# A change to a kernel

A Trainium2 kernel in Tile for eight cores. Each change is traced through the code before it is run; then its result is given, and at the end why.

## The inputs

From the reference program:

~~~python
kernel_name = 'mk_sandwich_d1_jaxref_r8_87afa9'
~~~

The reference program's inputs, by name, type and shape, before any split over the cores:

~~~text
L0_attn_x: bfloat16 [8, 1024, 128]
L0_attn_Wq: bfloat16 [128, 512]
L0_attn_Wk: bfloat16 [128, 512]
L0_attn_Wv: bfloat16 [128, 512]
L0_attn_Wa: bfloat16 [128, 512]
L0_attn_ba: bfloat16 [512]
L0_attn_Wo: bfloat16 [512, 128]
L0_attn_gamma: bfloat16 [128]
L0_attn_beta: bfloat16 [128]
L0_ffn_gate_w: bfloat16 [8, 128]
L0_ffn_w_gate: bfloat16 [8, 128, 176]
L0_ffn_w_up: bfloat16 [8, 128, 176]
L0_ffn_w_down: bfloat16 [8, 176, 128]
L0_ffn_sw_gate: bfloat16 [128, 352]
L0_ffn_sw_up: bfloat16 [128, 352]
L0_ffn_sw_down: bfloat16 [352, 128]
~~~

## The kernel

This version passes the check below.

~~~python
from contextlib import ExitStack
import concourse.bass as bass
import concourse.tile as tile
from concourse import mybir
BF = mybir.dt.bfloat16
F32 = mybir.dt.float32
FH = mybir.dt.float16
ALU = mybir.AluOpType
ACT = mybir.ActivationFunctionType
AX = mybir.AxisListType
PE = mybir.EngineType.PE
T = 1024
D = 128
DH = 64
NC = 8
E = 8
LN_EPS = 1e-5
GROUP = [list(range(8))]
ROWS = [128, 128, 96] + [128] * 8 + [112] * 4
def input_shard_spec():
    return {"L0_attn_x": (("core_a", "core_b", "hbm"), None, None)}
def kernel(tc, ins, outs):
    nc = tc.nc
    out = outs[0]
    V, S, G, P = nc.vector, nc.scalar, nc.gpsimd, nc.tensor
    def bc(ap, shape):
        return ap.broadcast_to(shape)
    with (
        tc.sbuf_pool(name="const", bufs=1) as cst,
        tc.sbuf_pool(name="work", bufs=1) as wk,
        tc.psum_pool(name="ps", bufs=1) as ps,
        ExitStack() as stack,
    ):
        wide = [stack.enter_context(tc.psum_pool(name="wide", bufs=1))]
        def big(name, dtype=F32, shape=None):
            return wide[0].tile(shape or [128, 1024], dtype, name=name, tag="big", bufs=3)
        def single(name, tag, dtype=F32, shape=None):
            return wide[0].tile(shape or [128, 512], dtype, name=name, tag=tag, bufs=3)
        def small(name, dtype=F32, shape=None):
            return ps.tile(shape or [128, 512], dtype, name=name, tag="small", bufs=2)
        x = cst.tile([128, NC, D], BF, name="x")
        gam = cst.tile([128, 1], BF, name="gam")
        bet = cst.tile([128, 1], BF, name="bet")
        wz = cst.tile([128, 512], BF, name="wz")
        bap = cst.tile([128, 512], BF, name="bap")
        ws = {n: cst.tile([128, 512], BF, name=n) for n in ("Wa", "Wk", "Wq", "Wv")}
        wo = cst.tile([128, 4, 128], BF, name="wo")
        gw = cst.tile([E, D], BF, name="gw")
        wg = cst.tile([128, 15, 128], BF, name="wg")
        wu = cst.tile([128, 15, 128], BF, name="wu")
        wd = cst.tile([128, 15, 128], BF, name="wd")
        def load_inputs():
            V.memset(wz[:], 0.0)
            V.memset(bap[:], 0.0)
            xsrc = ins["L0_attn_x"][0, :, :].rearrange("(h p c) d -> p h c d", h=2, p=128)
            nc.sync.dma_start(out=x[:, 0:4, :], in_=xsrc[:, 0, :, :])
            nc.scalar.dma_start(out=x[:, 4:8, :], in_=xsrc[:, 1, :, :])
            nc.sync.dma_start(out=gam[:], in_=ins["L0_attn_gamma"][:].unsqueeze(1))
            nc.sync.dma_start(out=bet[:], in_=ins["L0_attn_beta"][:].unsqueeze(1))
            nc.sync.dma_start(out=ws["Wa"][:], in_=ins["L0_attn_Wa"][:, :])
            nc.sync.dma_start(out=bap[0:1, :], in_=ins["L0_attn_ba"][:].unsqueeze(0))
            for n in ("Wk", "Wq", "Wv"):
                nc.sync.dma_start(out=ws[n][:], in_=ins["L0_attn_" + n][:, :])
            nc.sync.dma_start(out=wo[:], in_=ins["L0_attn_Wo"][:, :].rearrange("(h p) d -> p h d", p=128))
            nc.sync.dma_start(out=gw[:], in_=ins["L0_ffn_gate_w"][:, :])
        def load_ffn():
            for w, sn, en in ((wg, "sw_gate", "w_gate"), (wu, "sw_up", "w_up")):
                s_ = ins["L0_ffn_" + sn]
                e_ = ins["L0_ffn_" + en].rearrange("e d f -> d e f")
                nc.sync.dma_start(out=w[:, 0:2, :], in_=s_[:, 0:256].rearrange("d (a f) -> d a f", a=2))
                nc.sync.dma_start(out=w[:, 2, 0:96], in_=s_[:, 256:352])
                nc.sync.dma_start(out=w[:, 3:11, :], in_=e_[:, :, 0:128])
                lo = ins["L0_ffn_" + en].rearrange("(q b) d f -> d b q f", b=2)
                nc.sync.dma_start(out=w[:, 11:15, 0:48], in_=lo[:, 0, :, 128:176])
                nc.sync.dma_start(out=w[:, 11:15, 64:112], in_=lo[:, 1, :, 128:176])
            sd = ins["L0_ffn_sw_down"]
            ed = ins["L0_ffn_w_down"].rearrange("e f d -> f e d")
            nc.sync.dma_start(out=wd[:, 0:2, :], in_=sd[0:256, :].rearrange("(a f) d -> f a d", a=2))
            nc.sync.dma_start(out=wd[0:96, 2, :], in_=sd[256:352, :])
            nc.sync.dma_start(out=wd[:, 3:11, :], in_=ed[0:128, :, :])
            ld = ins["L0_ffn_w_down"].rearrange("(q b) f d -> f b q d", b=2)
            nc.sync.dma_start(out=wd[0:48, 11:15, :], in_=ld[128:176, 0, :, :])
            nc.sync.dma_start(out=wd[64:112, 11:15, :], in_=ld[128:176, 1, :, :])
        ident = cst.tile([128, 128], BF, name="ident")
        idh = cst.tile([128, 128], FH, name="idh")
        nidh = cst.tile([128, 128], FH, name="nidh")
        tri = cst.tile([128, 128], BF, name="tri")
        trc = cst.tile([128, 128], BF, name="trc")
        row0 = cst.tile([128, 128], BF, name="row0")
        ones2 = cst.tile([128, 2], BF, name="ones2")
        mhalf = cst.tile([128, 8], F32, name="mhalf")
        epsc = cst.tile([128, 1], F32, name="epsc")
        gamf = cst.tile([128, 1], F32, name="gamf")
        betf = cst.tile([128, 1], F32, name="betf")
        def constants():
            G.memset(ident[:], 0.0)
            G.affine_select(out=ident[:], in_=ident[:], compare_op=ALU.not_equal, fill=1.0, base=0,
                            pattern=[[-1, 128]], channel_multiplier=1)
            G.memset(tri[:], 1.0)
            G.affine_select(out=tri[:], in_=tri[:], compare_op=ALU.is_ge, fill=0.0, base=0,
                            pattern=[[1, 128]], channel_multiplier=-1)
            V.memset(mhalf[:], -0.5)
            V.memset(ones2[:], 0.0)
            V.memset(ones2[0:64, 0:1], 1.0)
            V.memset(ones2[64:128, 1:2], 1.0)
            V.memset(row0[:], 0.0)
            V.memset(row0[0:1, :], 1.0)
            V.memset(epsc[:], LN_EPS)
            V.tensor_copy(idh[:], ident[:])
            V.tensor_scalar(out=nidh[:], in0=ident[:], scalar1=-0.5, scalar2=None, op0=ALU.mult)
        def late_constants():
            V.tensor_copy(trc[:], tri[:])
            V.tensor_scalar(out=trc[0:64, :], in0=tri[0:64, :], scalar1=-1.0, scalar2=None, op0=ALU.add)
            G.memset(wg[:, 11:15, 48:64], 0.0)
            G.memset(wu[:, 11:15, 48:64], 0.0)
            G.memset(wd[32:64, 11:15, :], 0.0)
            G.memset(wd[96:128, 2, :], 0.0)
            G.memset(wd[96:128, 11:15, :], 0.0)
        st = wk.tile([128, NC, 6], F32, name="st")
        mv = wk.tile([128, NC, 2], F32, name="mv")
        ve = wk.tile([128, 2, NC], F32, name="ve")
        rs = wk.tile([128, 2, NC], F32, name="rs")
        nb = wk.tile([128, NC], F32, name="nb")
        xc = wk.tile([128, NC, D], F32, name="xc")
        z = wk.tile([128, NC, D], FH, name="z")
        xa = wk.tile([128, NC, D], FH, name="xa")
        xnT = wk.tile([128, T], FH, name="xnT")
        sp = wk.tile([128, NC, 512], BF, name="sp")
        nrm = wk.tile([128, NC, 8], F32, name="nrm")
        lnr = wk.tile([128, NC, 8], FH, name="lnr")
        Sb = wk.tile([128, 4, DH, NC - 1], FH, name="Sb")
        oT = wk.tile([128, 4, T], FH, name="oT")
        ss = wk.tile([128, 3, NC], F32, name="ss")
        rr = wk.tile([128, 3, NC], F32, name="rr")
        x1c = wk.tile([128, NC, D], F32, name="x1c")
        x1 = wk.tile([128, NC, D], F32, name="x1")
        hb = wk.tile([128, NC, D], FH, name="hb")
        hT = wk.tile([128, T], FH, name="hT")
        junk = wk.tile([128, 128], F32, name="junk")
        cw = wk.tile([128, NC, E], BF, name="cw")
        cT = wk.tile([E, T], BF, name="cT")
        cd = nc.dram_tensor("cdram", [E, T], BF)
        cb = wk.tile([128, E, T], BF, name="cb")
        woc = cst.tile([128, 4, 128], FH, name="woc")
        wdc = cst.tile([128, 15, 128], BF, name="wdc")
        gwT = cst.tile([128, E], BF, name="gwT")
        res = [wk.tile([128, 4, D], BF, name=f"res{h}") for h in range(2)]
        allr = [wk.tile([128, 8, 4, D], BF, name=f"allr{h}") for h in range(2)]
        def ln_stats(j):
            for c in (2 * j, 2 * j + 1):
                V.bn_stats(out=st[:, c, :], in_=x[:, c, :])
        def ln_rs(j):
            sl = slice(2 * j, 2 * j + 2)
            for c in (2 * j, 2 * j + 1):
                V.bn_aggr(out=mv[:, c, :], in_=st[:, c, :])
            V.tensor_scalar(out=ve[:, 0, sl], in0=mv[:, sl, 1], scalar1=1.0 + LN_EPS, scalar2=LN_EPS * LN_EPS,
                            op0=ALU.mult, op1=ALU.add)
            G.tensor_tensor(out=rs[:, 0, sl], in0=ve[:, 0, sl], in1=mhalf[:, 0:2], op=ALU.pow)
        def ln_nb(j):
            sl = slice(2 * j, 2 * j + 2)
            V.scalar_tensor_tensor(out=nb[:, sl], in0=mv[:, sl, 0], scalar=-1.0, in1=rs[:, 0, sl], op0=ALU.mult, op1=ALU.mult)
        def ln_z(c, on_act):
            if on_act:
                S.activation(out=z[:, c, :], in_=x[:, c, :], func=ACT.Identity, scale=rs[:, 0, c:c + 1], bias=nb[:, c:c + 1])
            else:
                V.tensor_scalar(out=z[:, c, :], in0=x[:, c, :], scalar1=mv[:, c, 0:1], scalar2=rs[:, 0, c:c + 1],
                                op0=ALU.subtract, op1=ALU.mult)
        def ln_t(zp, c):
            P.transpose(zp[:, (c % 4) * 128:(c % 4 + 1) * 128], z[:, c, :], idh[:])
        def ln_evac(zp, h, j, on_act):
            o = xnT[:, h * 512:(h + 1) * 512].rearrange("d (p c) -> d c p", c=4)[:, 2 * j:2 * j + 2, :]
            i = zp[:, 256 * j:256 * j + 256].rearrange("d (c p) -> d c p", c=2)
            if on_act:
                S.activation(out=o, in_=i, func=ACT.Identity, scale=gamf[:], bias=betf[:])
            else:
                V.tensor_scalar(out=o, in0=i, scalar1=gamf[:], scalar2=betf[:], op0=ALU.mult, op1=ALU.add)
        def gates(c):
            ap_ = big("aps", shape=[128, 2, 512])
            for i in range(2):
                P.matmul(ap_[:, i, :], xnT[:, (c + i) * 128:(c + i + 1) * 128], ws["Wa"][:], start=True, stop=False)
                P.matmul(ap_[:, i, :], row0[:], bap[:], start=False, stop=True)
            S.activation(out=sp[:, c:c + 2, :], in_=ap_[:], func=ACT.Softplus, scale=-1.0)
        def proj(w, hp, name):
            t = big(name)
            for i in range(2):
                P.matmul(t[:, i * 512:(i + 1) * 512], ws[w][:, hp * 128:(hp + 1) * 128], xnT[:, i * 512:(i + 1) * 512],
                         start=True, stop=True)
            return t
        sq = [wk.tile([128, T], BF, name=f"sq{hp}", tag="sq", bufs=4) for hp in range(4)]
        def ksquare(hp, on_act):
            kp = proj("Wk", hp, "kn")
            if on_act:
                S.activation(out=sq[hp][:], in_=kp[:], func=ACT.Square)
            else:
                kc = wk.tile([128, T], BF, name="kc")
                V.tensor_copy(kc[:], kp[:])
                V.tensor_tensor(out=sq[hp][:], in0=kc[:], in1=kc[:], op=ALU.mult)
        nps = []
        def norm_sums(hp):
            if hp == 0:
                nps.append(small("nps")[:, 0:64].rearrange("p (c n) -> p c n", c=NC))
            for c in range(NC):
                P.matmul(nps[0][:, c, 2 * hp:2 * hp + 2], sq[hp][:, c * 128:(c + 1) * 128], ones2[:], start=True, stop=True,
                         skip_group_check=True)
        def norms():
            V.tensor_scalar(out=nrm[:], in0=nps[0], scalar1=1e-24, scalar2=None, op0=ALU.max)
            S.activation(out=lnr[:], in_=nrm[:], func=ACT.Ln)
        qt = [wk.tile([128, T], BF, name=f"qt{hp}") for hp in range(4)]
        kt = [wk.tile([128, T], BF, name=f"kt{hp}") for hp in range(4)]
        vv = [wk.tile([128, NC, 2, DH], FH, name=f"v{hp}") for hp in range(4)]
        Dg = wk.tile([128, 4, NC], F32, name="Dg")
        l1s, lbs, eqs, eks, kTs = {}, {}, {}, {}, {}
        def decay_sum(hp):
            l1s[hp] = big("l1")
            for c in range(NC):
                P.matmul(l1s[hp][:, c * 128:(c + 1) * 128], sp[:, c, hp * 128:(hp + 1) * 128], trc[:], start=(c % 4 == 0), stop=False,
                         skip_group_check=True)
        def norm_spread(hp, eng):
            lbs[hp] = wk.tile([128, NC, 2, DH], FH, name="lb", tag="sq", bufs=4)
            eng.tensor_copy(lbs[hp][:], bc(lnr[:, :, 2 * hp:2 * hp + 2].unsqueeze(3), [128, NC, 2, DH]))
        def decay_q(hp):
            eqs[hp] = wk.tile([128, T], F32, name="eq", bufs=2)
            S.activation(out=eqs[hp][:], in_=l1s[hp][:], func=ACT.Exp, scale=-1.0)
        def decay_acc(hp):
            for c in range(NC):
                P.matmul(l1s[hp][:, c * 128:(c + 1) * 128], lbs[hp][:, c, :, :], nidh[:], start=False, stop=True,
                         skip_group_check=True)
        def decay_k(hp):
            eks[hp] = wk.tile([128, T], F32, name="ek", bufs=2)
            S.activation(out=eks[hp][:], in_=l1s[hp][:], func=ACT.Exp)
        gps = []
        def chunk_decay_mm():
            gp = small("gp")[:, 0:32].rearrange("p (h c) -> p h c", h=4)
            gps.append(gp)
            for hp in range(4):
                hs = slice(hp * 128, (hp + 1) * 128)
                for c in range(NC):
                    P.matmul(gp[:, hp, c:c + 1], sp[:, c, hs], ones2[:, 0:1], start=True, stop=(c == 0), skip_group_check=True)
                    if c > 0:
                        P.matmul(gp[:, hp, c:c + 1], sp[:, c - 1, hs], ones2[:, 1:2], start=False, stop=True, skip_group_check=True)
        def chunk_decay():
            S.activation(out=Dg[:], in_=gps[0], func=ACT.Exp, scale=-1.0)
            G.memset(Dg[:, :, 0:1], 0.0)
        qps = {}
        def q_mm(hp):
            qps[hp] = proj("Wq", hp, "qp")
        def q_dve(hp):
            V.tensor_tensor(out=qt[hp][:], in0=qps[hp][:], in1=eqs[hp][:], op=ALU.mult)
        kps = {}
        def k_mm(hp):
            kps[hp] = proj("Wk", hp, "kp")
        def k_dve(hp):
            V.tensor_tensor(out=kt[hp][:], in0=kps[hp][:], in1=eks[hp][:], op=ALU.mult)
        def vproj(hp):
            hs = slice(hp * 128, (hp + 1) * 128)
            vp = big("vp", shape=[128, NC, 2, DH])
            for c in range(NC):
                P.matmul(vp[:, c, :, :], xnT[:, c * 128:(c + 1) * 128], ws["Wv"][:, hs], start=True, stop=True)
            S.activation(out=vv[hp][:], in_=vp[:], func=ACT.Copy)
        def ktrans(hp):
            tp = small("tp", BF, [128, NC, 128])
            for c in range(NC):
                P.transpose(tp[:, c, :], kt[hp][:, c * 128:(c + 1) * 128], ident[:])
            kTs[hp] = wk.tile([128, NC, 128], BF, name="ktT", bufs=2)
            S.activation(out=kTs[hp][:], in_=tp[:], func=ACT.Copy)
        Dbs = {}
        def spread_decay(hp):
            Dbs[hp] = wk.tile([128, DH, NC - 1], F32, name="Db", bufs=4)
            G.tensor_copy(Dbs[hp][:], bc(Dg[:, hp, 0:NC - 1].unsqueeze(1), [128, DH, NC - 1]))
        def states(hp):
            Db = Dbs[hp]
            up = small("up", shape=[128, DH, NC - 1])
            for c in range(NC - 1):
                for e in range(2):
                    P.matmul(up[64 * e:64 * e + 64, :, c], kTs[hp][:, c, 64 * e:64 * e + 64], vv[hp][:, c, e, :],
                             start=True, stop=True, skip_group_check=True)
            Sh = wk.tile([128, DH, NC - 1], F32, name="Sh", bufs=2)
            V.tensor_tensor_scan(out=Sh[:].rearrange("p i c -> p (i c)"), data0=Db[:].rearrange("p i c -> p (i c)"),
                                 data1=up[:].rearrange("p i c -> p (i c)"), initial=0.0, op0=ALU.mult, op1=ALU.add)
            for a, b in ((0, 3), (3, 7)):
                G.tensor_tensor(out=Sb[:, hp, :, a:b], in0=Sh[:, :, a:b],
                                in1=bc(Dg[:, hp, a + 1:b + 1].unsqueeze(1), [128, DH, b - a]), op=ALU.mult)
        Ats = {}
        def scores(hp, h, pool_mask=False):
            sc = big("sc", shape=[128, 2, 4, 128])
            for i in range(4):
                c = 4 * h + i
                for e in range(2):
                    P.matmul(sc[:, e, i, :], kt[hp][64 * e:64 * e + 64, c * 128:(c + 1) * 128],
                             qt[hp][64 * e:64 * e + 64, c * 128:(c + 1) * 128], start=True, stop=True)
            At = wk.tile([128, 2, 4, 128], FH, name="At", bufs=4)
            Ats[hp, h] = At
            a8, s8 = At[:].rearrange("p e c t -> p (e c) t"), sc[:].rearrange("p e c t -> p (e c) t")
            if pool_mask:
                Af = wk.tile([128, 8, 128], F32, name="Af")
                S.activation(out=Af[:], in_=s8, func=ACT.Copy)
                G.affine_select(out=a8, in_=Af[:], compare_op=ALU.is_ge, fill=0.0, base=0, pattern=[[0, 8], [1, 128]],
                                channel_multiplier=-1)
            else:
                V.tensor_tensor(out=a8, in0=s8, in1=bc(tri[:].unsqueeze(1), [128, 8, 128]), op=ALU.mult)
        def outputs(hp, h):
            op_, At = small("op", shape=[128, 4, 128]), Ats[hp, h]
            first = [True, True]
            for i in range(4):
                c = 4 * h + i
                for e in range(2):
                    P.matmul(op_[64 * e:64 * e + 64, i, :], vv[hp][:, c, e, :], At[:, e, i, :],
                             start=first[e], stop=(c == 0), skip_group_check=True)
                    first[e] = False
            for c in range(max(1, 4 * h), 4 * h + 4):
                for e in range(2):
                    P.matmul(op_[64 * e:64 * e + 64, c % 4, :], Sb[64 * e:64 * e + 64, hp, :, c - 1],
                             qt[hp][64 * e:64 * e + 64, c * 128:(c + 1) * 128],
                             start=False, stop=True, skip_group_check=True)
            S.activation(out=oT[:, hp, h * 512:(h + 1) * 512], in_=op_[:], func=ACT.Copy)
        wm = wk.tile([128, 19], F32, name="wm")
        def row_means(src, a, b, o):
            V.tensor_reduce(out=wm[:, o + a:o + b], in_=src[:, a:b, :], axis=AX.X, op=ALU.add)
        tsum = wk.tile([128, 11, 64], F32, name="tsum")
        def row_means_pool():
            G.tensor_tensor(out=tsum[:], in0=wd[:, 4:15, 0:64], in1=wd[:, 4:15, 64:128], op=ALU.add)
            w = 32
            while w > 1:
                G.tensor_tensor(out=tsum[:, :, 0:w], in0=tsum[:, :, 0:w], in1=tsum[:, :, w:2 * w], op=ALU.add)
                w //= 2
            G.tensor_tensor(out=wm[:, 8:19].unsqueeze(2), in0=tsum[:, :, 0:1], in1=tsum[:, :, 1:2], op=ALU.add)
        def center(dst, src, a, b, o):
            G.tensor_scalar(out=wm[:, o + a:o + b], in0=wm[:, o + a:o + b], scalar1=1.0 / D, scalar2=None, op0=ALU.mult)
            G.tensor_tensor(out=dst[:, a:b, :], in0=src[:, a:b, :], in1=bc(wm[:, o + a:o + b].unsqueeze(2), [128, b - a, 128]),
                            op=ALU.subtract)
        def residuals():
            G.tensor_scalar(out=ve[:, 1, :], in0=mv[:, :, 1], scalar1=LN_EPS, scalar2=None, op0=ALU.add)
            G.tensor_tensor(out=rs[:, 1, :], in0=ve[:, 1, :], in1=mhalf[:], op=ALU.pow)
            G.tensor_tensor(out=xc[:], in0=x[:], in1=bc(mv[:, :, 0:1], [128, NC, D]), op=ALU.subtract)
            G.tensor_tensor(out=xa[:], in0=xc[:], in1=bc(rs[:, 1, :].unsqueeze(2), [128, NC, D]), op=ALU.mult)
        def rsq(k, h):
            sl = slice(4 * h, 4 * h + 4)
            if k < 2 and h == 0:
                S.activation(out=ss[:, k, sl], in_=ss[:, k, sl], func=ACT.Ln, bias=epsc[:])
                S.activation(out=rr[:, k, sl], in_=ss[:, k, sl], func=ACT.Exp, scale=-0.5)
            else:
                G.tensor_scalar(out=ss[:, k, sl], in0=ss[:, k, sl], scalar1=LN_EPS, scalar2=None, op0=ALU.add)
                G.tensor_tensor(out=rr[:, k, sl], in0=ss[:, k, sl], in1=mhalf[:, 0:4], op=ALU.pow)
        def mean_sq(k, c, src):
            S.activation(out=junk[:], in_=src, func=ACT.Square, scale=float(D) ** -0.5, accum_out=ss[:, k, c:c + 1])
        rps, ms = {}, {}
        def mid_wo(h, hps):
            if 0 in hps:
                rps[h] = small("rp", shape=[128, 4, 128])
                for i in range(4):
                    P.matmul(rps[h][:, i, :], idh[:], xa[:, 4 * h + i, :], start=(i == 0), stop=False, skip_group_check=True)
            for hp in hps:
                for i in range(4):
                    P.matmul(rps[h][:, i, :], oT[:, hp, h * 512 + i:(h + 1) * 512:4], woc[:, hp, :], start=False, stop=(hp == 3),
                             skip_group_check=True)
        def mid_ss1(h):
            for i in range(4):
                mean_sq(0, 4 * h + i, rps[h][:, i, :])
            rsq(0, h)
        def mid_x1(h):
            for i in range(4):
                c = 4 * h + i
                V.scalar_tensor_tensor(out=x1c[:, c, :], in0=rps[h][:, i, :], scalar=rr[:, 0, c:c + 1], in1=xc[:, c, :],
                                       op0=ALU.mult, op1=ALU.add)
                mean_sq(1, c, x1c[:, c, :])
            rsq(1, h)
        def mid_h(h):
            sl = slice(4 * h, 4 * h + 4)
            hp_ = small("hp", FH, [128, 512])
            for i in range(4):
                c = 4 * h + i
                V.tensor_scalar(out=hb[:, c, :], in0=x1c[:, c, :], scalar1=rr[:, 1, c:c + 1], scalar2=None, op0=ALU.mult)
                P.transpose(hp_[:, i * 128:(i + 1) * 128], hb[:, c, :], idh[:])
            V.tensor_copy(hT[:, h * 512:(h + 1) * 512], hp_[:])
            G.tensor_tensor(out=x1[:, sl, :], in0=x1c[:, sl, :], in1=bc(mv[:, sl, 0:1], [128, 4, D]), op=ALU.add)
        def mid_logits(h):
            ms[h] = small("lp")
            lp = ms[h][:, 0:32].rearrange("p (c e) -> p c e", c=4)
            for i in range(4):
                P.matmul(lp[:, i, :], hT[:, h * 512 + i * 128:h * 512 + (i + 1) * 128], gwT[:], start=True, stop=True,
                         skip_group_check=True)
        def mid_route(h):
            sl = slice(4 * h, 4 * h + 4)
            lp = ms[h][:, 0:32].rearrange("p (c e) -> p c e", c=4)
            m8 = wk.tile([128, 4, 8], F32, name=f"m8_{h}")
            for i in range(4):
                V.max(out=m8[:, i, :], in_=lp[:, i, :])
            sm = wk.tile([128, 4, 1], F32, name=f"sm{h}")
            u = wk.tile([128, 4, E], F32, name=f"u{h}")
            mk = wk.tile([128, 4, E], F32, name=f"mk{h}")
            V.tensor_tensor(out=sm[:], in0=m8[:, :, 0:1], in1=m8[:, :, 1:2], op=ALU.add)
            V.scalar_tensor_tensor(out=u[:], in0=lp, scalar=-2.0, in1=bc(sm[:], [128, 4, E]), op0=ALU.mult, op1=ALU.add)
            V.tensor_tensor(out=mk[:], in0=lp, in1=bc(m8[:, :, 1:2], [128, 4, E]), op=ALU.is_ge)
            S.activation(out=u[:], in_=u[:], func=ACT.Tanh, scale=-0.5)
            V.tensor_scalar(out=mk[:], in0=mk[:], scalar1=1.25, scalar2=None, op0=ALU.mult)
            V.scalar_tensor_tensor(out=cw[:, sl, :], in0=u[:], scalar=1.0, in1=mk[:], op0=ALU.add, op1=ALU.mult)
        def spread_cw(h, e):
            t = single("cbp", ("g", "u")[e % 2], shape=[128, 4, 128])
            for i in range(4):
                P.matmul(t[:, i, :], bc(cw[:, 4 * h + i, e:e + 1], [128, 128]), ident[:], start=True, stop=True)
            S.activation(out=cb[:, e, h * 512:(h + 1) * 512].rearrange("p (i t) -> p i t", i=4), in_=t[:], func=ACT.Copy)
        def mid_cast(h):
            ts = slice(h * 512, (h + 1) * 512)
            cp = ms[h][0:E, 128:384].bitcast(BF)
            for i in range(4):
                P.transpose(cp[:, i * 128:(i + 1) * 128], cw[:, 4 * h + i, :], ident[:])
            V.tensor_copy(cT[:, ts], cp)
            nc.sync.dma_start(out=cd[:, ts], in_=cT[:, ts])
            for q in range(2):
                nc.sync.dma_start(out=cb[:, 4 * q:4 * q + 4, ts],
                                  in_=cd[4 * q:4 * q + 4, ts].unsqueeze(0).broadcast_to([128, 4, 512]))
        yps, xes, hhs = {}, {}, {}
        def ffn_begin(h):
            yps[h] = small("yp", shape=[128, 4, 128])
            xes[h] = wk.tile([128, E, 512], BF, name="xe", bufs=2)
        def scale_x(h, e, eng):
            ts = slice(h * 512, (h + 1) * 512)
            eng.tensor_tensor(out=xes[h][:, e, :], in0=hT[:, ts], in1=cb[:, e, ts], op=ALU.mult)
        def ffn_up(h, f):
            ts = slice(h * 512, (h + 1) * 512)
            n = ROWS[f]
            sg = wk.tile([128, 512], BF, name="sg", bufs=3)
            hh = wk.tile([128, 512], BF, name="hh", bufs=4)
            g = single("g", "g")
            P.matmul(g[0:n, :], wg[:, f, 0:n], hT[:, ts], start=True, stop=True)
            S.activation(out=sg[0:n, :], in_=g[0:n, :], func=ACT.Silu)
            u = single("u", "u")
            if f < 3:
                P.matmul(u[0:n, :], wu[:, f, 0:n], hT[:, ts], start=True, stop=True)
            elif f < 11:
                P.matmul(u[0:n, :], wu[:, f, 0:n], xes[h][:, f - 3, :], start=True, stop=True)
            else:
                e = 2 * (f - 11)
                P.matmul(u[0:64, :], wu[:, f, 0:64], xes[h][:, e, :], start=True, stop=True)
                P.matmul(u[64:112, :], wu[:, f, 64:112], xes[h][:, e + 1, :], start=True, stop=True)
            V.tensor_tensor(out=hh[0:n, :], in0=u[0:n, :], in1=sg[0:n, :], op=ALU.mult)
            hhs[h, f] = hh
        def ffn_down(h, f):
            n = ROWS[f]
            for i in range(4):
                P.matmul(yps[h][:, i, :], hhs[h, f][0:n, i * 128:(i + 1) * 128], wdc[0:n, f, :],
                         start=(f == 0 and i == 0), stop=(f == 14), skip_group_check=True)
        def ffn_ss(h, i):
            mean_sq(2, 4 * h + i, yps[h][:, i, :])
        def ffn_res(h, i):
            c = 4 * h + i
            V.scalar_tensor_tensor(out=res[h][:, i, :], in0=yps[h][:, i, :], scalar=rr[:, 2, c:c + 1], in1=x1[:, c, :],
                                   op0=ALU.mult, op1=ALU.add)
        with tc.manual_schedule():
            load_inputs()
            S.preload_act_table_set("softplus")
            constants()
            wps = big("wps")
            def warm(n):
                for _ in range(n):
                    P.matmul(wps[:, 0:512], wz[:, 0:128], wz[:], start=True, stop=True)
            warm(9)
            zp0 = small("zp", FH, [128, 512])
            zp1 = small("zp", FH, [128, 512])
            ln_stats(0)
            ln_rs(0)
            ln_stats(1)
            ln_rs(1)
            ln_z(0, False)
            ln_z(1, False)
            ln_t(zp0, 0)
            ln_t(zp0, 1)
            V.tensor_copy(gamf[:], gam[:])
            V.tensor_copy(betf[:], bet[:])
            ln_evac(zp0, 0, 0, True)
            warm(2)
            ln_stats(2)
            ln_z(2, False)
            ln_z(3, False)
            ln_t(zp0, 2)
            ln_t(zp0, 3)
            ln_rs(2)
            ln_evac(zp0, 0, 1, False)
            warm(3)
            ln_stats(3)
            ln_rs(3)
            gates(0)
            ln_z(4, False)
            ln_z(5, False)
            ln_t(zp1, 4)
            ln_t(zp1, 5)
            gates(2)
            ln_z(6, False)
            ln_z(7, False)
            ln_t(zp1, 6)
            ln_t(zp1, 7)
            ln_evac(zp1, 1, 0, False)
            ln_evac(zp1, 1, 1, False)
            warm(3)
            late_constants()
            residuals()
            load_ffn()
            gates(4)
            ksquare(0, False)
            gates(6)
            ksquare(1, True)
            ksquare(2, True)
            ksquare(3, False)
            norm_sums(0)
            norm_sums(1)
            S.preload_act_table_set("natural_log_exp_and_others")
            q_mm(0)
            decay_sum(0)
            norm_sums(2)
            norm_sums(3)
            norms()
            chunk_decay_mm()
            decay_q(0)
            norm_spread(0, V)
            for hp in range(1, 4):
                norm_spread(hp, G)
            k_mm(0)
            decay_acc(0)
            q_dve(0)
            decay_k(0)
            vproj(0)
            row_means(wo, 0, 4, 0)
            chunk_decay()
            for hp in range(4):
                spread_decay(hp)
            decay_sum(1)
            decay_q(1)
            k_dve(0)
            q_mm(1)
            q_dve(1)
            gt = small("gt", BF, [128, E])
            P.transpose(gt[:], gw[:], ident[0:E, 0:E])
            V.tensor_copy(gwT[:], gt[:])
            for i in range(1, 5):
                ktrans(i - 1)
                scores(i - 1, 0)
                if i < 4:
                    decay_acc(i)
                    decay_k(i)
                    vproj(i)
                states(i - 1)
                if i < 4:
                    k_mm(i)
                    k_dve(i)
                if i < 3:
                    decay_sum(i + 1)
                    decay_q(i + 1)
                if i >= 2:
                    outputs(i - 2, 0)
                if i < 3:
                    q_mm(i + 1)
                    q_dve(i + 1)
                if i == 1:
                    row_means(wd, 0, 4, 4)
                    row_means_pool()
                if i == 2:
                    center(woc, wo, 0, 4, 0)
                    center(wdc, wd, 0, 5, 4)
                if i == 3:
                    center(wdc, wd, 5, 11, 4)
            scores(0, 1)
            scores(1, 1)
            mid_wo(0, [0, 1, 2])
            scores(2, 1)
            outputs(3, 0)
            mid_wo(0, [3])
            mid_ss1(0)
            outputs(0, 1)
            scores(3, 1)
            outputs(1, 1)
            mid_x1(0)
            S.preload_act_table_set("silu_and_others")
            outputs(2, 1)
            mid_h(0)
            mid_logits(0)
            outputs(3, 1)
            mid_wo(1, [0, 1, 2, 3])
            stack.close()
            wide[0] = stack.enter_context(tc.psum_pool(name="ffn", bufs=1))
            ffn_begin(0)
            ffn_begin(1)
            ffn_up(0, 0)
            mid_route(0)
            ffn_up(0, 1)
            mid_ss1(1)
            for e in range(4):
                spread_cw(0, e)
                scale_x(0, e, V)
            ffn_up(0, 2)
            mid_x1(1)
            for e in range(4, E):
                spread_cw(0, e)
            ffn_down(0, 0)
            ffn_down(0, 1)
            center(wdc, wd, 11, 15, 4)
            mid_h(1)
            mid_logits(1)
            scale_x(0, 4, V)
            scale_x(0, 5, G)
            ffn_up(0, 3)
            mid_route(1)
            ffn_up(0, 4)
            ffn_down(0, 2)
            mid_cast(1)
            tiles = [(h, f) for h in range(2) for f in range(15)]
            sc_q = [(0, e, G) for e in range(6, E)] + [(1, e, G) for e in range(E)]
            for n in range(3, len(tiles)):
                if n + 2 < len(tiles):
                    ffn_up(*tiles[n + 2])
                if sc_q:
                    scale_x(*sc_q.pop(0))
                ffn_down(*tiles[n])
                if 16 <= n < 20:
                    ffn_ss(0, n - 16)
                if n == 19:
                    rsq(2, 0)
                if 21 <= n < 25:
                    ffn_res(0, n - 21)
            for i in range(4):
                ffn_ss(1, i)
            rsq(2, 1)
            for i in range(4):
                ffn_res(1, i)
        with tc.collective(replica_groups=GROUP, shared_outs=[a[:] for a in allr], sems=2) as cc:
            for h in range(2):
                inc = cc.remote_dma_broadcast_einops(allr[h][:], res[h][:], remote_sem=cc.sems[h], repeat="R p c d -> S p R c d")
                cc.wait_inc(cc.sems[h], inc, acquire=[allr[h][:]])
        for h in range(2):
            for q in range(2):
                (nc.sync, nc.scalar)[q].dma_start(
                    out=out[4 * q:4 * q + 4, h * 512:(h + 1) * 512, :].rearrange("r (p c) d -> p r c d", c=4),
                    in_=allr[h][:, 4 * q:4 * q + 4, :, :])
~~~

## The check

Each version is built for the chip and then run in the instruction-level simulator with its race detector on. The run must end, and the outputs must be finite and agree with the reference within bounds. A version can fail by a data race, a semaphore race, a deadlock, NaN or inf, wrong values, a read of memory that it has not written, or a refusal by the build. The simulator fills memory that was never written with NaN and refuses most reads of bytes that still belong to an earlier tile. Tile gives a tile its slot at its first write; tiles of one tag take their slots in the order in which the code first writes them, while other ready work may be reordered; a deadlock over slots is found when the kernel is built.

## Change 1, to the kernel above

~~~diff
--- before.py
+++ after.py
@@ -379,6 +379,7 @@
             for i in range(4):
                 P.matmul(lp[:, i, :], hT[:, h * 512 + i * 128:h * 512 + (i + 1) * 128], gwT[:], start=True, stop=True,
                          skip_group_check=True)
+        us, mks = {}, {}
         def mid_route(h):
             sl = slice(4 * h, 4 * h + 4)
             lp = ms[h][:, 0:32].rearrange("p (c e) -> p c e", c=4)
@@ -392,13 +393,22 @@
             V.scalar_tensor_tensor(out=u[:], in0=lp, scalar=-2.0, in1=bc(sm[:], [128, 4, E]), op0=ALU.mult, op1=ALU.add)
             V.tensor_tensor(out=mk[:], in0=lp, in1=bc(m8[:, :, 1:2], [128, 4, E]), op=ALU.is_ge)
             S.activation(out=u[:], in_=u[:], func=ACT.Tanh, scale=-0.5)
+            us[h], mks[h] = u, mk
+        def mid_route2(h):
+            sl = slice(4 * h, 4 * h + 4)
+            u, mk = us[h], mks[h]
             V.tensor_scalar(out=mk[:], in0=mk[:], scalar1=1.25, scalar2=None, op0=ALU.mult)
             V.scalar_tensor_tensor(out=cw[:, sl, :], in0=u[:], scalar=1.0, in1=mk[:], op0=ALU.add, op1=ALU.mult)
         def spread_cw(h, e):
             t = single("cbp", ("g", "u")[e % 2], shape=[128, 4, 128])
             for i in range(4):
                 P.matmul(t[:, i, :], bc(cw[:, 4 * h + i, e:e + 1], [128, 128]), ident[:], start=True, stop=True)
+            return t
+        def copy_cw(h, e, t):
             S.activation(out=cb[:, e, h * 512:(h + 1) * 512].rearrange("p (i t) -> p i t", i=4), in_=t[:], func=ACT.Copy)
+        def scale_x_direct(h, e, t):
+            V.tensor_tensor(out=xes[h][:, e, :].rearrange("p (i t) -> p i t", i=4),
+                            in0=hT[:, h * 512:(h + 1) * 512].rearrange("p (i t) -> p i t", i=4), in1=t[:], op=ALU.mult)
         def mid_cast(h):
             ts = slice(h * 512, (h + 1) * 512)
             cp = ms[h][0:E, 128:384].bitcast(BF)
@@ -450,10 +460,10 @@
             load_inputs()
             S.preload_act_table_set("softplus")
             constants()
-            wps = big("wps")
+            sink = big("sink")
             def warm(n):
                 for _ in range(n):
-                    P.matmul(wps[:, 0:512], wz[:, 0:128], wz[:], start=True, stop=True)
+                    P.matmul(sink[:, 0:512], wz[:, 0:128], wz[:], start=True, stop=True)
             warm(9)
             zp0 = small("zp", FH, [128, 512])
             zp1 = small("zp", FH, [128, 512])
@@ -514,9 +524,9 @@
             norm_spread(0, V)
             for hp in range(1, 4):
                 norm_spread(hp, G)
-            k_mm(0)
             decay_acc(0)
             q_dve(0)
+            k_mm(0)
             decay_k(0)
             vproj(0)
             row_means(wo, 0, 4, 0)
@@ -534,6 +544,8 @@
             for i in range(1, 5):
                 ktrans(i - 1)
                 scores(i - 1, 0)
+                if i == 4:
+                    mid_wo(0, [0, 1])
                 if i < 4:
                     decay_acc(i)
                     decay_k(i)
@@ -557,51 +569,66 @@
                     center(woc, wo, 0, 4, 0)
                     center(wdc, wd, 0, 5, 4)
                 if i == 3:
-                    center(wdc, wd, 5, 11, 4)
+                    center(wdc, wd, 5, 15, 4)
+            sink = big("sink")
             scores(0, 1)
             scores(1, 1)
-            mid_wo(0, [0, 1, 2])
+            warm(1)
+            outputs(3, 0)
+            mid_wo(0, [2, 3])
+            mid_ss1(0)
             scores(2, 1)
-            outputs(3, 0)
-            mid_wo(0, [3])
-            mid_ss1(0)
             outputs(0, 1)
+            warm(3)
+            mid_x1(0)
             scores(3, 1)
             outputs(1, 1)
-            mid_x1(0)
             S.preload_act_table_set("silu_and_others")
-            outputs(2, 1)
+            warm(3)
             mid_h(0)
             mid_logits(0)
-            outputs(3, 1)
-            mid_wo(1, [0, 1, 2, 3])
+            mid_route(0)
             stack.close()
             wide[0] = stack.enter_context(tc.psum_pool(name="ffn", bufs=1))
             ffn_begin(0)
             ffn_begin(1)
             ffn_up(0, 0)
-            mid_route(0)
+            mid_route2(0)
+            outputs(2, 1)
             ffn_up(0, 1)
+            for e in range(2):
+                t = spread_cw(0, e)
+                scale_x_direct(0, e, t)
+            outputs(3, 1)
+            ts_ = [spread_cw(0, 2), spread_cw(0, 3)]
+            for e in (2, 3):
+                copy_cw(0, e, ts_[e - 2])
+            ffn_up(0, 2)
+            mid_wo(1, [0, 1, 2, 3])
+            ffn_down(0, 0)
+            scale_x(0, 2, V)
+            scale_x(0, 3, G)
+            ffn_up(0, 3)
             mid_ss1(1)
-            for e in range(4):
-                spread_cw(0, e)
-                scale_x(0, e, V)
-            ffn_up(0, 2)
+            ts_ = [spread_cw(0, 4), spread_cw(0, 5)]
+            for e in (4, 5):
+                copy_cw(0, e, ts_[e - 4])
+            ffn_down(0, 1)
+            ffn_up(0, 4)
+            scale_x(0, 4, V)
+            ffn_down(0, 2)
             mid_x1(1)
-            for e in range(4, E):
-                spread_cw(0, e)
-            ffn_down(0, 0)
-            ffn_down(0, 1)
-            center(wdc, wd, 11, 15, 4)
-            mid_h(1)
-            mid_logits(1)
-            scale_x(0, 4, V)
+            ts_ = [spread_cw(0, 6), spread_cw(0, 7)]
+            for e in (6, 7):
+                copy_cw(0, e, ts_[e - 6])
             scale_x(0, 5, G)
-            ffn_up(0, 3)
-            mid_route(1)
-            ffn_up(0, 4)
-            ffn_down(0, 2)
-            mid_cast(1)
+            def mid_h1():
+                mid_h(1)
+                mid_logits(1)
+            def route1():
+                mid_route2(1)
+                mid_cast(1)
+            hooks = {4: mid_h1, 5: lambda: mid_route(1), 6: route1}
             tiles = [(h, f) for h in range(2) for f in range(15)]
             sc_q = [(0, e, G) for e in range(6, E)] + [(1, e, G) for e in range(E)]
             for n in range(3, len(tiles)):
@@ -610,6 +637,8 @@
                 if sc_q:
                     scale_x(*sc_q.pop(0))
                 ffn_down(*tiles[n])
+                if n in hooks:
+                    hooks[n]()
                 if 16 <= n < 20:
                     ffn_ss(0, n - 16)
                 if n == 19:
~~~

### Trace

1. Hunks, in order.
- `mid_route` is split. `us`/`mks` carry `u` and `mk` (SBUF tiles u0, mk0, u1, mk1) to `mid_route2`, which writes `cw`.
- `spread_cw` now returns its PSUM tile (tag g or u). `copy_cw` evacuates it to `cb`. `scale_x_direct` multiplies `hT` by the PSUM tile into `xes`.
- `wps` becomes `sink` (tag big).
- `k_mm(0)` moves behind `decay_acc(0)` and `q_dve(0)`.
- `mid_wo(0, [0, 1])` is pulled into trip i=4, so rp0 (tag small) is first written there.
- `center(wdc, wd, 5, 15, 4)` covers what two calls covered before.
- A second `sink` tile appears, and the tail is reordered: scores, warm, outputs, mid_*.
- After `stack.close()` the spreads, copies and scalings are interleaved. `mid_h(1)`, `mid_route(1)` and `mid_cast(1)` move into `hooks` at n=4, 5, 6.
- The tile loop calls `hooks[n]()` after `ffn_down`.

2. Does the `mid_route` split lose a value? `us[h], mks[h] = u, mk` is set in `mid_route(0)`, before `mid_route2(0)`. For h=1 the setter is the n=5 hook and the reader the n=6 hook. Tiles u0 and u1 have separate names, so h=1 does not reuse them. The lines that write `cw` are unchanged.

3. Is `scale_x_direct` legal? in0 is `hT` fp16 in SBUF, in1 is `t` fp32 in PSUM, out is `xes` bf16 in SBUF, all [128,4,128]. The Trainium skill's PSUM page permits one PSUM tensor input for VectorE. The value of `t` is a bf16 `cw` times one in fp32, so it equals what `cb` would hold. Numerically this is the same product.

4. `sink` and `warm`: does the closure see the second tile? Both assignments are to the same local of `kernel`, so `warm` reads the latest. Big slots at the tail: sc(0,1), sc(1,1), sink fill three; sc(2,1) takes the first once its mask multiply on DVE is done, and sc(3,1) the second. The last `warm(3)` precedes `stack.close()`, and no `big` call follows it. Nothing reads sink. These uses stay within the pool's life.

5. `k_mm(0)` moved: big first writes are kn(3), qp0, l1_0, kp0, vp0. kp0 takes kn(3)'s slot, released by the DVE copy in `ksquare(3, False)`. vp0 takes qp0's, released by `q_dve(0)`. `decay_acc(0)` on PE waits for `lbs[0]` from DVE, which precedes `q_dve(0)` there. No circle arises.

6. rp0 early: are its inputs ready? `outputs(0,0)` ran at i=2, `outputs(1,0)` at i=3, and `woc` was centred at i=2. Small tags at i=4: tp3, rp0, up3, op(2,0), then op(3,0), op(0,1). rp0 keeps one slot; the others follow each other in the second. up3 waits for the tp3 copy, op(2,0) for the scan of up3, op(3,0) for the ACT copy of op(2,0). rp0 is finished with in `mid_x1(0)`, then op(1,1), hp, lp0 follow. `mid_wo(0, [2, 3])` stands after `outputs(3, 0)`, so oT for 2 and 3 exists. No slot deadlock there.

7. Small slots after close: lp0's last reader is `mid_route(0)`. `yp` tiles get slots only at their first write. Order is op(2,1), op(3,1), rp1, yp0 (`ffn_down(0, 0)`), hp1, lp1, yp1 (n=15). rp1 is last read in `mid_x1(1)`, before the hooks. yp0 holds one slot to n=24 and hp1, lp1, yp1 pass through the other; lp1 is done at n=6. This works out.

8. Tags g/u and hh: g and u have three slots each; every tile is evacuated by ACT or DVE in code order. The fifth hh (0,4) needs hh(0,0), whose `ffn_down(0, 0)` is earlier on PE. At n=3, (0,5) needs hh(0,1), also already consumed. These advance.

9. `center(wdc, wd, 5, 15, 4)` reads wm columns 9 to 18. `row_means_pool` at i=1 wrote columns 8 to 18. Covered.

10. Activation sets: `mid_x1(0)` uses Ln and Exp before the silu preload; for h=1 `rsq` takes the GpSimd branch. Tanh follows the silu preload as before. Nothing is mis-set.

11. Does every `scale_x` find its `cb`? For h=0: e=0,1 go direct; e=2,3,4,5 follow `copy_cw`; e=6,7 come from `sc_q`, after `copy_cw(0,6)` and `(0,7)`. `cb[:, 0:2, 0:512]` is never written, but no `scale_x` reads it.

12. For h=1 the only writer of `cb[:, e, 512:1024]` is the DMA in `mid_cast(1)`, now in `route1` at hook n=6. `sc_q` is (0,6), (0,7), (1,0), (1,1), (1,2), and so on, popped once a trip from n=3:
- n=3: (0,6).
- n=4: (0,7), then hook `mid_h1`.
- n=5: `scale_x(1, 0, G)`, then hook `mid_route(1)`.
- n=6: `scale_x(1, 1, G)`, then `ffn_down`, then hook `route1`, which writes `cw`, `cT`, `cd` and `cb`.
- n=7: (1,2), after the write.

So (1,0) and (1,1) read `cb[:, 0, 512:]` and `cb[:, 1, 512:]` before any instruction in code order has written them. Before the change `mid_cast(1)` stood ahead of the loop.

13. Can reordering save it? Tile follows code order, so the read has no writer to wait for and the later DMA is ordered behind it as a write after a read. Is there old data? `cb` is one tile with bufs=1 and its own tag, first written by `copy_cw(0, 2)`, and only in the h=0 half. The bytes were never written, so they hold NaN. `hT` (h=1) exists from n=4; NaN times it gives NaN in `xes[1][:, 0:2, :]`, feeding `ffn_up(1, 3)`, `(1, 4)` and `(1, 11)`, then yp1, ss, res and out.

14. Weighing: the build shows no slot cycle and the operands are legal. The fault at n=5 and n=6 is certain on every schedule. It is a read of unwritten bytes, and the simulator's fill makes its first symptom a NaN on the GpSimd product. The forecast is failure by NaN, with a refusal of the unwritten read as the second candidate.

Verdict before the run: it produces NaN or inf (chance of passing: 3 in 100).

### Result

The version read memory that it had not written, or went out of bounds.

~~~text
concourse.bass_interp.WorkerFailure: Worker process crashed during simulation: 1 (exit code 1), 2 (exit code 1), 3 (exit code 1), 4 (exit code 1), 5 (exit code 1), 6 (exit code 1), 7 (exit code 1), 8 (exit code 1)
Worker 1 raised RuntimeError: Attempt to read data for sbuf tensor cb_154 (id: 53) accessed memory that's uninitialized
(The other workers' errors are in this exception's `raised`, and on stderr.)
~~~

## Trying a fix

Steps 12 and 13 found this fault: the refused tensor `cb_154`, on workers 1 to 8 alike, is `cb`, whose h=1 halves are read at n=5 and n=6 ahead of `route1`. Skipping these two pops keeps the hooks and gives each read its writer.

~~~diff
--- before.py
+++ after.py
@@ -635,5 +635,5 @@
                 if n + 2 < len(tiles):
                     ffn_up(*tiles[n + 2])
-                if sc_q:
+                if sc_q and n not in (5, 6):
                     scale_x(*sc_q.pop(0))
                 ffn_down(*tiles[n])
~~~

The pops at n=3 and n=4 still serve (0,6) and (0,7). (1,0) to (1,7) now fall at n=7 to n=14, after `mid_cast(1)` and before `ffn_up(1, 3)` at n=16, so no product is late. No space is added, and the DMA that GpSimd awaits depends only on earlier hooks. What remains is a second fault in the reordered tail that the first one hid; none shows in the code, so a pass is likely. Chance of passing: 90 in 100.

The patched version passed the check.

The run confirms that skipping the two pops is enough: no unwritten `cb` read remains and the outputs agree; the patched version was not run on a chip. The patch cures the fault, since each h=1 read now has its writer ahead of it. It drops no product: the eight h=1 products on GpSimd each fall two trips later, and the hooks stay as they are.

## Why change 1 failed

The deciding rule is one of trace order: Tile derives a read's wait from the writers traced before it, so a read traced ahead of its only writer has nothing to wait for. Before the change `mid_cast(1)` stood ahead of the loop, so every h=1 pop had its writer before it.

A chip would be harmed too: experts 0 and 1 of half 1 would be scaled by whatever those SBUF bytes held (by the code; not run).

The trace in hindsight. The fault was foreseen, but its first symptom was not, so the forecast was not fully right. Steps 12 and 13 decide the case, and the pop schedule in step 12 holds.

Step 14 is false in "the simulator's fill makes its first symptom a NaN": the run stopped at the read itself, which step 14 ranked only second. Step 13's path from `xes[1]` to out was thus never reached.

The failing run shows that the build found no slot deadlock, but says nothing about later values. The patched version's pass shows that the rest of the change hid no second fault from this check.

To carry over. When a producer moves from ahead of a loop into a hook at trip n, list which queued consumers are popped before the hook runs, in that trip or an earlier one, for each part of the buffer. A consumer traced before its only writer reads unwritten bytes, and for a GpSimd product reading SBUF, as here, this checker refuses the read itself.
